# A change to a kernel

A Trainium2 kernel in Tile for eight cores. Each change is traced through the code before it is run; then its result is given, and at the end why.

## The inputs

From the reference program:

~~~python
kernel_name = 'mk_seq_preln_d1_jaxref_r4_785af5'
~~~

The reference program's inputs, by name, type and shape, before any split over the cores:

~~~text
L0_attn_x: bfloat16 [32, 512, 256]
L0_attn_Wq: bfloat16 [256, 256]
L0_attn_Wk: bfloat16 [256, 256]
L0_attn_Wv: bfloat16 [256, 256]
L0_attn_Wu: bfloat16 [256, 256]
L0_attn_bu: bfloat16 [256]
L0_ffn_W_r: bfloat16 [256, 256]
L0_ffn_W_k: bfloat16 [256, 256]
L0_ffn_W_v: bfloat16 [256, 256]
L0_ffn_mu_r: bfloat16 [256]
L0_ffn_mu_k: bfloat16 [256]
~~~

## The kernel

This version passes the check below.

~~~python
import numpy as np
from concourse import bass, mybir
BF = mybir.dt.bfloat16
F32 = mybir.dt.float32
ACT = mybir.ActivationFunctionType
ALU = mybir.AluOpType
NB = 4
T = 512
C = 256
NCORES = 8
ND = 2
RC_MAX = 1e25
RC_MIN = 1e-30
def input_shard_spec():
    return {"L0_attn_x": (("core_a", "core_b", "hbm"), None, None)}
def _np_bf16(a):
    return a.astype(mybir.dt.np(BF))
def kernel(tc, ins, outs):
    nc = tc.nc
    x_d = ins["L0_attn_x"]
    out_d = outs[0]
    half = 128
    theta = (1.0 / 10000.0 ** (np.arange(half, dtype=np.float32) / np.float32(half))).astype(np.float32)
    ang = theta[:, None] * np.arange(T, dtype=np.float32)[None, :]
    cs_np = np.stack([np.cos(ang), np.sin(ang)], axis=1).astype(np.float32)
    cs_d = nc.inline_tensor(_np_bf16(cs_np.reshape(128, 2 * T)), name="rope_cs")
    id_d = nc.inline_tensor(_np_bf16(np.eye(128, dtype=np.float32)), name="ident")
    aug_d = nc.inline_tensor(_np_bf16(np.stack([np.zeros((4, 4 * T)), np.ones((4, 4 * T))]).astype(np.float32)), name="aug")
    ET = mybir.EngineType
    from contextlib import ExitStack
    with ExitStack() as es:
        const = es.enter_context(tc.tile_pool(name="const", bufs=1))
        wk = es.enter_context(tc.tile_pool(name="wk", bufs=2))
        wk4 = es.enter_context(tc.tile_pool(name="wk4", bufs=5))
        wkp = es.enter_context(tc.tile_pool(name="wkp", bufs=10))
        ps_s = es.enter_context(tc.tile_pool(name="ps_s", bufs=3, space=bass.MemoryType.PSUM))
        ps_av = es.enter_context(tc.tile_pool(name="ps_av", bufs=1, space=bass.MemoryType.PSUM))
        ps_m = es.enter_context(tc.tile_pool(name="ps_m", bufs=1, space=bass.MemoryType.PSUM))
        every = const.tile([128, 2 * NB - 2, NCORES, 2 * C], BF, name="every")
        evl = [const.tile([128, NCORES, C + (2 if i == 2 else 0)], BF, name=f"evl{i}") for i in range(4)]
        main = es.enter_context(ExitStack())
        cc_ = main.enter_context(tc.collective(replica_groups=[list(range(8))],
                                               shared_outs=[every[:]] + [e[:] for e in evl], sems=2 * NB + 2))
        engines = {ET.PE, ET.Activation, ET.DVE, ET.Pool, ET.SP}
        main.enter_context(tc.manual_schedule(engines=engines))
        def mt(shape, dt, name):
            return ps_m.tile(shape, dt, tag="m", name=name)
        def st_(shape, dt, name):
            return ps_s.tile(shape, dt, tag="s", name=name)
        xt = [const.tile([128, 4, C], BF, name=f"x{b}") for b in range(NB)]
        ident = const.tile([128, 128], BF, name="identb")
        cs = const.tile([128, 2, T], BF, name="cs")
        def load_x(b, t0, t1, eng):
            eng.dma_start(out=xt[b][:, t0:t1, :],
                              in_=x_d[b, 128 * t0:128 * t1].rearrange("(a p) c -> p a c", p=128))
        def load_w(name, perm, eng):
            w = const.tile([128, 2, C], BF, name="w_" + name)
            src = ins[name]
            pat = "(p a) c -> p a c" if perm else "(a p) c -> p a c"
            eng.dma_start(out=w[:], in_=src[:, :].rearrange(pat, a=2))
            return w
        load_x(0, 0, 2, nc.sync)
        w_q = load_w("L0_attn_Wq", True, nc.scalar)
        load_x(0, 2, 4, nc.sync)
        nc.scalar.dma_start(out=ident[:], in_=id_d[:, :])
        nc.sync.dma_start(out=cs[:].rearrange("p a t -> p (a t)"), in_=cs_d[:, :])
        w_k = load_w("L0_attn_Wk", True, nc.scalar)
        w_v = load_w("L0_attn_Wv", False, nc.scalar)
        load_x(1, 0, 4, nc.sync)
        late = {}
        for key, name in (("r", "L0_ffn_W_r"), ("u", "L0_attn_Wu"), ("k", "L0_ffn_W_k"), ("v", "L0_ffn_W_v")):
            late[key] = load_w(name, False, nc.sync)
        mhalf = const.tile([128, 4], F32, name="mhalf")
        nc.gpsimd.memset(mhalf[:], -0.5)
        mu = const.tile([128, 2, 2], F32, name="mu")
        bu = const.tile([128, C], F32, name="bu")
        bub = const.tile([128, C], BF, name="bub")
        avg = const.tile([128, 128], BF, name="avg")
        qk = [const.tile([128, 4, 2, T], BF, name=f"qk{i}") for i in range(2)]
        va = [const.tile([128, 4, 16, 17], BF, name=f"va{i}") for i in range(2)]
        nc.vector.memset(qk[0][:].rearrange("p a b t -> p (a b t)").bitcast(F32), 0.0)
        nc.gpsimd.memset(va[0][:, :, :, 16:17], 1.0)
        def late_loads():
            for b in range(2, NB):
                load_x(b, 0, 4, nc.sync)
            nc.gpsimd.dma_start(out=mu[:, 0, :], in_=ins["L0_ffn_mu_r"][:].rearrange("(a p) -> p a", p=128))
            nc.gpsimd.dma_start(out=mu[:, 1, :], in_=ins["L0_ffn_mu_k"][:].rearrange("(a p) -> p a", p=128))
            nc.gpsimd.dma_start(out=bu[:], in_=ins["L0_attn_bu"][:].unsqueeze(0).broadcast_to([128, C]))
            nc.gpsimd.memset(qk[1][:].rearrange("p a b t -> p (a b t)").bitcast(F32), 0.0)
            nc.gpsimd.memset(va[1][:, :, :, 16:17], 1.0)
            nc.gpsimd.memset(avg[:], 1.0 / 128)
            nc.gpsimd.tensor_copy(bub[:], bu[:])
        def transpose_w(w, p):
            for cc in range(2):
                for dd in range(2):
                    nc.tensor.transpose(p[:, cc, dd * 128:(dd + 1) * 128], w[:, dd, cc * 128:(cc + 1) * 128], ident[:])
        def wt_tile(name):
            return const.tile([128, 2, C], BF, name="wt_" + name)
        ffw = {}
        def ffn_u():
            p = mt([128, 2, C], BF, "pw")
            transpose_w(late["u"], p)
            ffw["u"] = wt_tile("u")
            nc.vector.tensor_copy(ffw["u"][:], p[:])
        def ffn_plain(key):
            p = mt([128, 2, C], BF, "pw")
            transpose_w(late[key], p)
            ffw[key] = wt_tile("f" + key)
            nc.vector.tensor_copy(ffw[key][:], p[:])
        def fold_mu(key, i):
            a, bb = (w_q, w_k) if i == 0 else (w_v, late["u"])
            nc.gpsimd.tensor_tensor(out=a[:], in0=ffw[key][:], in1=mu[:, i, :].unsqueeze(2).broadcast_to([128, 2, C]), op=ALU.mult)
            nc.gpsimd.tensor_tensor(out=bb[:], in0=ffw[key][:], in1=a[:], op=ALU.subtract)
            ffw[key + "a"], ffw[key + "b"] = a, bb
        def ffn_v():
            p = mt([128, 2, C], BF, "pw")
            transpose_w(late["v"], p)
            ffw["v"] = wt_tile("v2")
            nc.vector.tensor_scalar_mul(ffw["v"][:], p[:], 0.5)
        def ln_stats(src, n):
            st = wk4.tile([128, n, 6], F32, tag=f"st{n}", name="st")
            mv = wk4.tile([128, n, 2], F32, tag=f"mv{n}", name="mv")
            rs = wk4.tile([128, n], F32, tag=f"rs{n}", name="rs")
            for i in range(n):
                nc.vector.bn_stats(out=st[:, i, :], in_=src[:, i, :])
            for i in range(n):
                nc.vector.bn_aggr(out=mv[:, i, :], in_=st[:, i, :])
            nc.vector.tensor_scalar(out=rs[:], in0=mv[:, :, 1], scalar1=1e-5, scalar2=None, op0=ALU.add)
            nc.gpsimd.tensor_tensor(out=rs[:], in0=rs[:], in1=mhalf[:, :n], op=ALU.pow)
            return mv, rs
        def ln_apply(src, n, out, mv, rs):
            for i in range(n):
                nc.vector.tensor_scalar(out=out[:, i, :], in0=src[:, i, :], scalar1=mv[:, i, 0:1],
                                        scalar2=rs[:, i:i + 1], op0=ALU.subtract, op1=ALU.mult)
        rcs = const.tile([128, 4 * NB, 2, 8, 1], F32, name="rcs")
        state = {}
        xnT = [None] * NB
        xb = [None] * NB
        def pre_stats(b, h):
            state[("mv", h)] = ln_stats(xt[b][:, 2 * h:2 * h + 2, :], 2)
        def pre_apply(b):
            xn = wk.tile([128, 4, C], BF, tag="xn", name="xn")
            state["xn"] = xn
            for h in range(2):
                ln_apply(xt[b][:, 2 * h:2 * h + 2, :], 2, xn[:, 2 * h:2 * h + 2, :], *state[("mv", h)])
        def pre_xb(b, t0):
            if t0 == 0:
                xb[b] = wk.tile([128, 4, C], F32, tag="xb", name="xb")
            for t in range(t0, t0 + 2):
                nc.gpsimd.tensor_tensor(out=xb[b][:, t, :], in0=xt[b][:, t, :], in1=bu[:], op=ALU.add)
        def pre_xnT(b):
            xn = state["xn"]
            p = mt([128, 2, T], BF, "pxt")
            for cc in range(2):
                for t in range(4):
                    nc.tensor.transpose(p[:, cc, t * 128:(t + 1) * 128], xn[:, t, cc * 128:(cc + 1) * 128], ident[:])
            xnT[b] = wk.tile([128, 2, T], BF, tag="xnT", name="xnT")
            nc.vector.tensor_copy(xnT[b][:], p[:])
        def proj(b, w_i, e, p, t0, t1):
            wt = (wt_q, wt_k)[w_i]
            wtv = wt[:].rearrange("p a (e d) -> p a e d", e=2)
            for cc in range(2):
                nc.tensor.matmul(p, lhsT=wtv[:, cc, e, :], rhs=xnT[b][:, cc, t0:t1], start=(cc == 0), stop=(cc == 1))
        def pre_proj(b, w_i, e):
            if e == 0:
                state[("tt", w_i)] = wk.tile([128, 4, T], BF, tag="ropet", name="ropet")
            p = mt([128, T], F32, "pqk")
            proj(b, w_i, e, p[:], 0, T)
            eo = wk.tile([128, T], BF, tag="eo", name="eo")
            nc.vector.tensor_copy(eo[:], p[:])
            state[("eo", w_i, e)] = eo
        def pre_cs(w_i, e, eng):
            eng.tensor_tensor(out=state[("tt", w_i)][:, 2 * e:2 * e + 2, :],
                              in0=state[("eo", w_i, e)][:].unsqueeze(1).broadcast_to([128, 2, T]), in1=cs[:], op=ALU.mult)
        def rope(b, w0, w1, eng_re, eng_im, tt, t0, t1, tag, q2=None):
            n = t1 - t0
            pool = wk if tag == "f" else const
            re = pool.tile([128, w1 - w0, n], BF, tag="re" + tag, name="re")
            im = pool.tile([128, w1 - w0, n], BF, tag="im" + tag, name="im")
            eng_re.tensor_tensor(out=re[:], in0=tt[:, :, 0, :], in1=tt[:, :, 3, :], op=ALU.subtract)
            eng_im.tensor_tensor(out=im[:], in0=tt[:, :, 1, :], in1=tt[:, :, 2, :], op=ALU.add)
            for g in range(4):
                for r, (t_, q_) in enumerate(((re, nc.sync), (im, q2 or nc.sync))):
                    q_.dma_start(out=qk[b % 2][r:128:4, g, w0:w1, t0:t1], in_=t_[32 * g:32 * g + 32, :, :])
        def pre_v(b, tp, p=None, eng=None):
            if p is None:
                p = mt([128, 2, C], F32, "pv")
            for t in range(2):
                tok = (2 * tp + t) * 128
                for cc in range(2):
                    nc.tensor.matmul(p[:, t, :], lhsT=xnT[b][:, cc, tok:tok + 128], rhs=wt_v[:, cc, :],
                                     start=(cc == 0), stop=(cc == 1))
            if eng is None:
                nc.vector.tensor_copy(va[b % 2][:, 2 * tp:2 * tp + 2, :, 0:16],
                                      p[:].rearrange("p t (h d) -> p t h d", d=16))
            else:
                nc.scalar.copy(va[b % 2][:, 2 * tp:2 * tp + 2, :, 0:16],
                               p[:].rearrange("p t (h d) -> p t h d", d=16))
        x2T = [None] * NB
        def post_at(u):
            at = state[("attn", u)]
            p = mt([128, 2, 256], BF, "pat")
            for cc in range(2):
                for t in range(2):
                    nc.tensor.transpose(p[:, cc, t * 128:(t + 1) * 128], at[:, t, cc * 128:(cc + 1) * 128], ident[:])
            atT = wk.tile([128, 2, 256], BF, tag="atT", name="atT")
            nc.vector.tensor_copy(atT[:], p[:])
            state[("atT", u)] = atT
        def post_wu(u):
            b, qh = divmod(u, 2)
            atT = state[("atT", u)]
            p2 = mt([128, 2, C], F32, "pwu")
            for t in range(2):
                for cc in range(2):
                    nc.tensor.matmul(p2[:, t, :], lhsT=atT[:, cc, t * 128:(t + 1) * 128], rhs=ffw["u"][:, cc, :],
                                     start=(cc == 0), stop=(cc == 1))
            x1 = wk.tile([128, 2, C], F32, tag="x1", name="x1")
            nc.vector.tensor_tensor(out=x1[:], in0=p2[:], in1=xb[b][:, 2 * qh:2 * qh + 2, :], op=ALU.add)
            state[("x1", u)] = x1
        def post_stats(u):
            state["mv2"] = ln_stats(state[("x1", u)], 2)
        def post_apply(u):
            x2n = wk.tile([128, 2, C], BF, tag="x2n", name="x2n")
            ln_apply(state[("x1", u)], 2, x2n, *state["mv2"])
            state["x2n"] = x2n
        def post_x2T(u):
            b, qh = divmod(u, 2)
            x2n = state["x2n"]
            p = mt([128, 2, 256], BF, "px2")
            for cc in range(2):
                for t in range(2):
                    nc.tensor.transpose(p[:, cc, t * 128:(t + 1) * 128], x2n[:, t, cc * 128:(cc + 1) * 128], ident[:])
            if qh == 0:
                x2T[b] = wk.tile([128, 2, 2 + T], BF, tag="x2T", name="x2T")
                nc.vector.memset(x2T[b][:, :, 0:2], 0.0)
            o = 2 + 256 * qh
            xx = x2T[b]
            nc.vector.tensor_copy(xx[:, :, o:o + 256], p[:])
            dx = wk.tile([128, 2, 256], BF, tag="dx", name="dx")
            xp = xx[:, :, o - 1:o + 255]
            nc.vector.tensor_tensor(out=dx[:], in0=xx[:, :, o:o + 256], in1=xp, op=ALU.subtract)
            xk = wk.tile([128, 2, 256], BF, tag="xk", name="xk")
            xr = wk.tile([128, 2, 256], BF, tag="xr", name="xr")
            state[("xk", u)], state[("xr", u)] = xk, xr
            state["dx"] = dx
        def post_mix(u, eng_r):
            b, qh = divmod(u, 2)
            o = 2 + 256 * qh
            xp, dx, xk, xr = x2T[b][:, :, o - 1:o + 255], state["dx"], state[("xk", u)], state[("xr", u)]
            for cc in range(2):
                nc.vector.scalar_tensor_tensor(out=xk[:, cc, :], in0=dx[:, cc, :], scalar=mu[:, 1, cc:cc + 1],
                                               in1=xp[:, cc, :], op0=ALU.mult, op1=ALU.add)
            if eng_r is None:
                return
            if eng_r is nc.vector:
                for cc in range(2):
                    nc.vector.scalar_tensor_tensor(out=xr[:, cc, :], in0=dx[:, cc, :], scalar=mu[:, 0, cc:cc + 1],
                                                   in1=xp[:, cc, :], op0=ALU.mult, op1=ALU.add)
                return
            nc.gpsimd.tensor_tensor(out=xr[:], in0=dx[:], in1=mu[:, 0, :].unsqueeze(2).broadcast_to([128, 2, 256]),
                                    op=ALU.mult)
            nc.gpsimd.tensor_tensor(out=xr[:], in0=xr[:], in1=xp, op=ALU.add)
        def post_k(u):
            xk = state[("xk", u)]
            p = mt([128, 2, 256], F32, "pk")
            for f in range(2):
                for cc in range(2):
                    nc.tensor.matmul(p[:, f, :], lhsT=ffw["k"][:, cc, f * 128:(f + 1) * 128],
                                     rhs=xk[:, cc, :], start=(cc == 0), stop=(cc == 1))
            ks = wk.tile([128, 2, 256], BF, tag="ks", name="ks")
            rk = wk.tile([128, 2, 256], BF, tag="rk", name="rk")
            nc.vector.tensor_scalar_max(rk[:], p[:], 0.0)
            nc.vector.tensor_tensor(out=ks[:], in0=rk[:], in1=rk[:], op=ALU.mult)
            state[("ks", u)] = ks
        def post_r(u):
            xr = state[("xr", u)]
            p2 = mt([128, 2, C], F32, "pr")
            for t in range(2):
                for cc in range(2):
                    nc.tensor.matmul(p2[:, t, :], lhsT=xr[:, cc, 128 * t:128 * t + 128], rhs=ffw["r"][:, cc, :],
                                     start=(cc == 0), stop=(cc == 1))
            state["zr"] = p2
        def post_tanh(u):
            th = wk.tile([128, 2, C], F32, tag="th", name="th")
            nc.scalar.activation(th[:], state["zr"][:], ACT.Tanh, scale=0.5)
            state[("th", u)] = th
        def post_v2(u, y_eng=nc.gpsimd):
            b, qh = divmod(u, 2)
            ks, th, x1 = state[("ks", u)], state[("th", u)], state[("x1", u)]
            p = mt([128, 2, C], F32, "pv2")
            for t in range(2):
                for f in range(2):
                    nc.tensor.matmul(p[:, t, :], lhsT=ks[:, f, t * 128:(t + 1) * 128], rhs=ffw["v"][:, f, :],
                                     start=(f == 0), stop=(f == 1))
            o = wk.tile([128, 2, C], F32, tag="o", name="o")
            nc.vector.scalar_tensor_tensor(out=o[:], in0=th[:], scalar=1.0, in1=p[:], op0=ALU.add, op1=ALU.mult)
            y = wk.tile([128, 2 * C], BF, tag="y", name="y")
            (y_eng or nc.vector).tensor_tensor(out=y[:], in0=o[:].rearrange("p a c -> p (a c)"),
                                    in1=x1[:].rearrange("p a c -> p (a c)"), op=ALU.add)
            if y_eng is None:
                return y
            cc_.remote_dma_broadcast_einops(every[:, u], y[:], remote_sem=cc_.sems[u], repeat="R p f -> S p R f")
        def store(u):
            b, qh = divmod(u, 2)
            cc_.wait_inc(cc_.sems[u], 16, acquire=[every[:, u]])
            store_rows(u)
        def store_rows(u):
            b, qh = divmod(u, 2)
            for t in range(2):
                o0 = qh * 256 + t * 128
                nc.sync.dma_start(
                    out=out_d[:, o0:o0 + 128, :].rearrange("(r b) p c -> b p r c", b=NB)[b],
                    in_=every[:, u, :, t * C:(t + 1) * C])
        NSLOT = 8 * 2 * NB
        order = [(g, kp) for g in range(4) for kp in range(2)]
        order0 = [(g, kp) for kp in range(2) for g in range(4)]
        def gk(k):
            return order0[k] if k < 8 and not state.get("redo") else order[k % 8]
        s_tiles = {}
        p_tiles = {}
        LAST = NSLOT - 16
        def split(k):
            return k >= LAST and not state.get("redo")
        def emit_S(k):
            u, i = divmod(k, 8)
            b, qh = divmod(u, 2)
            g, kp = gk(k)
            if split(k):
                sub, g = divmod(k - LAST, 4)
                q0 = sub * 128
                tl = [st_([128, 2, 4, 128], F32, "s") for _ in range(2)]
                for kc in range(4):
                    for j in range(4):
                        nc.tensor.matmul(tl[j // 2][:, j % 2, kc, :],
                                         lhsT=qk[b % 2][32 * j:32 * j + 32, g, 1, kc * 128:(kc + 1) * 128],
                                         rhs=qk[b % 2][32 * j:32 * j + 32, g, 0, q0:q0 + 128],
                                         start=(kc == 0), stop=(kc == 3), skip_group_check=True)
                s_tiles[k] = tl
                return
            tl = [st_([128, 2, 2, 256], F32, "s") for _ in range(2)]
            for kl in range(2):
                for j in range(4):
                    kc = 2 * kp + kl
                    nc.tensor.matmul(tl[j // 2][:, j % 2, kl, :],
                                     lhsT=qk[b % 2][32 * j:32 * j + 32, g, 1, kc * 128:(kc + 1) * 128],
                                     rhs=qk[b % 2][32 * j:32 * j + 32, g, 0, qh * 256:(qh + 1) * 256],
                                     start=(kl == 0), stop=(kl == 1), skip_group_check=True)
            s_tiles[k] = tl
        def emit_exp(k, h):
            p = wkp.tile([128, 2, 2, 256], BF, tag="p", name="p")
            if split(k):
                p = p[:].rearrange("p j a q -> p j (a q)").rearrange("p j (c q) -> p j c q", c=4)
                nc.scalar.activation(p, s_tiles[k][h][:], ACT.Exp, scale=0.25)
            else:
                nc.scalar.activation(p[:], s_tiles[k][h][:], ACT.Exp, scale=0.25)
            p_tiles[(k, h)] = p
        def emit_AV(k, hh):
            u, i = divmod(k, 8)
            b, qh = divmod(u, 2)
            g, kp = gk(k)
            if split(k):
                sub, g = divmod(k - LAST, 4)
                if g % 2 == 0 and hh == 0:
                    full = state["avf"] = ps_av.tile([128, 512], F32, tag="av", name="av")
                    state["av"] = full[:, 0:136].rearrange("p (h d) -> p h d", d=17)
                    if g == 0:
                        state[("attn7", sub)] = wk.tile([128, C], BF, tag="attn", name="attn7")
                av = state["av"]
                p = p_tiles.pop((k, hh))
                for jj in range(2):
                    j = 2 * hh + jj
                    for kc in range(4):
                        nc.tensor.matmul(av[:, 4 * (g % 2) + j, :], lhsT=p[:, jj, kc, :], rhs=va[b % 2][:, kc, 4 * g + j, :],
                                         start=(g % 2, j, kc) == (0, 0, 0), stop=(g % 2, j, kc) == (1, 3, 3),
                                         skip_group_check=True)
                if (g % 2, hh) == (1, 1):
                    rc = rcs[:, 2 * u + g // 2, sub % 2]
                    nc.vector.reciprocal(rc, av[:, :, 16:17])
                    hb = (g // 2) * 128
                    nc.vector.tensor_tensor(
                        out=state[("attn7", sub)][:, hb:hb + 128].rearrange("p (h d) -> p h d", d=16),
                        in0=av[:, :, 0:16], in1=rc.broadcast_to([128, 8, 16]), op=ALU.mult)
                return
            if (g % 2, kp, hh) == (0, 0, 0):
                full = state["avf"] = ps_av.tile([128, 512], F32, tag="av", name="av")
                state["av"] = full[:, 0:272].rearrange("p (t h d) -> p t h d", t=2, d=17)
                if g == 0:
                    state[("attn", u)] = wk.tile([128, 2, C], BF, tag="attn", name="attn")
            av = state["av"]
            p = p_tiles.pop((k, hh))
            for jj in range(2):
                j = 2 * hh + jj
                for kl in range(2):
                    for t in range(2):
                        first = (g % 2, kp, j, kl, t) == (0, 0, 0, 0, 0)
                        last = (g % 2, kp, j, kl, t) == (1, 1, 3, 1, 1)
                        nc.tensor.matmul(av[:, t, 4 * (g % 2) + j, :], lhsT=p[:, jj, kl, t * 128:(t + 1) * 128],
                                         rhs=va[b % 2][:, 2 * kp + kl, 4 * g + j, :], start=first, stop=last,
                                         skip_group_check=True)
            if (g % 2, kp, hh) == (1, 1, 1):
                rc = rcs[:, 2 * u + g // 2]
                nc.vector.reciprocal(rc, av[:, :, :, 16:17])
                hb = (g // 2) * 128
                nc.vector.tensor_tensor(
                    out=state[("attn", u)][:, :, hb:hb + 128].rearrange("p t (h d) -> p t h d", d=16),
                    in0=av[:, :, :, 0:16], in1=rc.broadcast_to([128, 2, 8, 16]), op=ALU.mult)
        def keep_clock(n):
            for _ in range(n):
                nc.tensor.matmul(state["avf"][:, 272:512], lhsT=ident[:], rhs=wt_q[:, 0, 0:240], start=False, stop=False,
                                 skip_group_check=True)
        av_plan = {k: [(k - 1, 0), (k - 1, 1)] for k in range(1, NSLOT + 1)}
        for k, src in ((3, ()), (4, ()), (5, (4,)), (6, (5,)), (7, (2, 3)), (8, (6, 7))):
            av_plan[k] = [(i, h) for i in src for h in range(2)]
        B7 = NB - 1
        def tt_(shape, dt, name):
            return wk.tile(shape, dt, tag=name, name=name)
        def l_at(t, ccs, eng):
            if ("atT7", t) not in state:
                state[("atT7", t)] = tt_([128, 2, 128], BF, "atT")
            p = mt([128, len(ccs), 128], BF, "pat")
            for i, cc in enumerate(ccs):
                nc.tensor.transpose(p[:, i, :], state[("attn7", t)][:, cc * 128:(cc + 1) * 128], ident[:])
            eng(state[("atT7", t)][:, ccs[0]:ccs[-1] + 1, :], p[:])
        def l_wu(t):
            p = mt([128, C], F32, "pwu")
            for cc in range(2):
                nc.tensor.matmul(p[:], lhsT=state[("atT7", t)][:, cc, :], rhs=ffw["u"][:, cc, :], start=(cc == 0), stop=(cc == 1))
            x1 = state[("x17", t)] = const.tile([128, 1, C], F32, name=f"x1q{t}")
            nc.vector.tensor_tensor(out=x1[:, 0, :], in0=p[:], in1=xb[B7][:, t, :], op=ALU.add)
        def l_stats(t):
            state[("ln7", t)] = ln_stats(state[("x17", t)], 1)
        def tail_wu(t, cc):
            if cc == 0:
                pw = state["pw7"] = st_([128, C], F32, "pwu")
                nc.tensor.matmul(pw[:], lhsT=ident[:], rhs=xt[B7][:, t, :], start=True, stop=False)
                nc.tensor.matmul(pw[:], lhsT=avg[:], rhs=bub[:], start=False, stop=False)
            nc.tensor.matmul(state["pw7"][:], lhsT=state[("atT7", t)][:, cc, :], rhs=ffw["u"][:, cc, :], start=False, stop=(cc == 1))
        def tail_stats(t):
            x1 = state[("x17", t)] = const.tile([128, 1, C], F32, name=f"x1q{t}")
            state[("ln7", t)] = ln_stats(state["pw7"][:].unsqueeze(1), 1)
            nc.scalar.copy(x1[:, 0, :], state["pw7"][:])
        def l_apply(t):
            x2n = state[("x2n7", t)] = tt_([128, 1, C], BF, "x2n")
            ln_apply(state[("x17", t)], 1, x2n, *state[("ln7", t)])
        def l_x2T(t, eng, alloc=mt):
            p = alloc([128, 2, 128], BF, "px2")
            for cc in range(2):
                nc.tensor.transpose(p[:, cc, :], state[("x2n7", t)][:, 0, cc * 128:(cc + 1) * 128], ident[:])
            ot = 2 + 128 * t
            if t == 0:
                x2T[B7] = wk.tile([128, 2, 2 + T], BF, tag="x2T", name="x2T")
                nc.vector.memset(x2T[B7][:, :, 0:2], 0.0)
            eng(x2T[B7][:, :, ot:ot + 128], p[:])
        def l_mix(t):
            ot = 2 + 128 * t
            xx = x2T[B7]
            dx = tt_([128, 2, 128], BF, "dx")
            xp = xx[:, :, ot - 1:ot + 127]
            nc.vector.tensor_tensor(out=dx[:], in0=xx[:, :, ot:ot + 128], in1=xp, op=ALU.subtract)
            xk = state[("xk7", t)] = tt_([128, 2, 128], BF, "xk")
            for cc in range(2):
                nc.vector.scalar_tensor_tensor(out=xk[:, cc, :], in0=dx[:, cc, :], scalar=mu[:, 1, cc:cc + 1],
                                               in1=xp[:, cc, :], op0=ALU.mult, op1=ALU.add)
            xr = state[("xr7", t)] = tt_([128, 2, 128], BF, "xr")
            nc.gpsimd.tensor_tensor(out=xr[:], in0=dx[:], in1=mu[:, 0, :].unsqueeze(2).broadcast_to([128, 2, 128]), op=ALU.mult)
            nc.gpsimd.tensor_tensor(out=xr[:], in0=xr[:], in1=xp, op=ALU.add)
        def l_km(t, alloc):
            p = alloc([128, C], F32, "pk7")
            for f in range(2):
                for cc in range(2):
                    nc.tensor.matmul(p[:, f * 128:(f + 1) * 128], lhsT=ffw["k"][:, cc, f * 128:(f + 1) * 128],
                                     rhs=state[("xk7", t)][:, cc, :], start=(cc == 0), stop=(cc == 1))
            rk = state[("rk7", t)] = tt_([128, 2, 128], BF, "rk")
            nc.vector.tensor_scalar_max(rk[:].rearrange("p a c -> p (a c)"), p[:], 0.0)
            l_sq(t)
        def l_rm(t, alloc):
            p = state[("zr7", t)] = alloc([128, C], F32, "pr7")
            for cc in range(2):
                nc.tensor.matmul(p[:], lhsT=state[("xr7", t)][:, cc, :], rhs=ffw["r"][:, cc, :], start=(cc == 0), stop=(cc == 1))
        def l_k(t, alloc=mt, tail=False):
            ot = 2 + 128 * t
            p = alloc([128, C], F32, "pk7")
            for f in range(2):
                for i, (w, sh) in enumerate((("ka", 0), ("kb", 1))):
                    for cc in range(2):
                        nc.tensor.matmul(p[:, f * 128:(f + 1) * 128], lhsT=ffw[w][:, cc, f * 128:(f + 1) * 128],
                                         rhs=x2T[B7][:, cc, ot - sh:ot - sh + 128], start=(i + cc == 0), stop=(i + cc == 2))
            rk = state[("rk7", t)] = tt_([128, 2, 128], BF, "rk")
            if tail:
                nc.scalar.activation(rk[:].rearrange("p a c -> p (a c)"), p[:], ACT.Relu)
            else:
                nc.vector.tensor_scalar_max(rk[:].rearrange("p a c -> p (a c)"), p[:], 0.0)
                l_sq(t)
        def l_sq(t):
            ks = state[("ks7", t)] = tt_([128, 2, 128], BF, "ks")
            nc.vector.tensor_tensor(out=ks[:], in0=state[("rk7", t)][:], in1=state[("rk7", t)][:], op=ALU.mult)
        def l_r(t, alloc=mt):
            ot = 2 + 128 * t
            p = state[("zr7", t)] = alloc([128, C], F32, "pr7")
            for i, (w, sh) in enumerate((("ra", 0), ("rb", 1))):
                for cc in range(2):
                    nc.tensor.matmul(p[:], lhsT=x2T[B7][:, cc, ot - sh:ot - sh + 128], rhs=ffw[w][:, cc, :],
                                     start=(i + cc == 0), stop=(i + cc == 2))
        def l_tanh(t):
            th = state[("th7", t)] = tt_([128, C], F32, "th")
            nc.scalar.activation(th[:], state[("zr7", t)][:], ACT.Tanh, scale=0.5)
        yl = [None] * 4
        def l_v2(t, y_eng, alloc=mt):
            pv2 = alloc([128, C], F32, "pv2")
            for f in range(2):
                nc.tensor.matmul(pv2[:], lhsT=state[("ks7", t)][:, f, :], rhs=ffw["v"][:, f, :], start=(f == 0), stop=(f == 1))
            oo = tt_([128, C], F32, "o")
            nc.vector.scalar_tensor_tensor(out=oo[:], in0=state[("th7", t)][:], scalar=1.0, in1=pv2[:], op0=ALU.add, op1=ALU.mult)
            if yl[t] is None:
                yl[t] = tt_([128, C], BF, "y")
            state[("y7", t)] = y_eng.tensor_tensor(out=yl[t][:, 0:C], in0=oo[:], in1=state[("x17", t)][:, 0, :], op=ALU.add)
            cc_.remote_dma_broadcast_einops(evl[t][:], yl[t][:], remote_sem=cc_.sems[2 * NB - 2 + t], repeat="R p f -> S p R f")
        def l_store(t):
            cc_.wait_inc(cc_.sems[2 * NB - 2 + t], 16, acquire=[evl[t][:]])
            return store_last(t)
        def store_last(t):
            return nc.sync.dma_start(out=out_d[:, t * 128:(t + 1) * 128, :].rearrange("(r b) p c -> b p r c", b=NB)[B7],
                                     in_=evl[t][:, :, 0:C])
        lim = const.tile([128, 4], F32, name="lim")
        def range_limits(i0, i1, c):
            rcf = rcs[:, i0:i1].rearrange("p u t h o -> p (u t h o)")
            nc.vector.tensor_reduce(out=lim[:, c:c + 1], in_=rcf, axis=mybir.AxisListType.X, op=ALU.max)
            nc.vector.tensor_reduce(out=lim[:, c + 1:c + 2], in_=rcf, axis=mybir.AxisListType.X, op=ALU.min)
        def range_flag():
            over = tt_([128, 1], F32, "over")
            flag = tt_([128, 1], BF, "flag")
            hi = tt_([128, 1], F32, "lhi")
            lo = tt_([128, 1], F32, "llo")
            nc.vector.tensor_tensor(out=hi[:], in0=lim[:, 0:1], in1=lim[:, 2:3], op=ALU.max)
            nc.vector.tensor_tensor(out=lo[:], in0=lim[:, 1:2], in1=lim[:, 3:4], op=ALU.min)
            nc.vector.tensor_scalar(out=over[:], in0=hi[:], scalar1=RC_MAX, scalar2=None, op0=ALU.is_gt)
            nc.vector.scalar_tensor_tensor(out=flag[:], in0=lo[:], scalar=RC_MIN, in1=over[:], op0=ALU.is_lt, op1=ALU.max)
            state["flag"] = flag
        def flag_mean(eng):
            pf = ps_av.tile([128, 2], F32, tag="av", name="pflag")
            nc.tensor.matmul(pf[:, 0:1], lhsT=avg[:], rhs=state["flag"][:], start=True, stop=True)
            eng(yl[2][:, C:C + 2], pf[:, 0:1].broadcast_to([128, 2]))
        jobs = {}
        jobs = {}
        def at(k, pos, fn):
            jobs.setdefault((k, pos), []).append(fn)
        def run(k, pos):
            for f in jobs.get((k, pos), []):
                f()
        for u in range(2 * NB - 2):
            k0 = 8 * (u + 1)
            if u < 2 * NB - 3:
                v2 = (13, "b", post_v2) if u < 2 * NB - 4 else (11, "a", post_v2)
                steps = ((1, "a", post_at), (2, "a", post_wu), (2, "b", post_stats), (4, "a", post_apply), (5, "a", post_x2T),
                         (5, "b", lambda u: post_mix(u, nc.gpsimd)), (7, "a", post_k), (8, "a", post_r), (8, "t", post_tanh),
                         v2, (15, "b", store))
            else:
                steps = ((1, "a", post_at), (2, "a", post_wu), (2, "b", post_stats), (3, "b", post_apply), (5, "a", post_x2T),
                         (5, "b", lambda u: post_mix(u, nc.gpsimd)), (7, "a", post_k), (8, "a", post_r), (8, "t", post_tanh),
                         (10, "a", post_v2), (13, "b", store))
            for s_, pos, fn in steps:
                at(min(k0 + s_, NSLOT + 1), pos, lambda u=u, fn=fn: fn(u))
        at(45, "b", lambda: fold_mu("r", 0))
        at(50, "b", lambda: fold_mu("k", 1))
        cp = nc.vector.tensor_copy
        pool = nc.gpsimd
        for t, plan in enumerate((
                ((53, "b", "at"), (54, "b", "wu"), (55, "b", "ap"), (57, "b", "xT"), (57, "b", "mx"), (59, "a", "k"), (60, "a", "r"),
                 (60, "t", "th"), (62, "a", "v2"), (65, "b", "st")),
                ((57, "a", "at"), (58, "b", "wu"), (59, "b", "ap"), (61, "b", "xT"), (61, "b", "mx"), (63, "a", "k"), (63, "b", "r"),
                 (63, "t", "th")),
                ((61, "a", "at"), (62, "b", "wu")))):
            for k, pos, what in plan:
                at(k, pos, {"at": lambda t=t: l_at(t, (0, 1), cp), "wu": lambda t=t: (l_wu(t), l_stats(t)),
                            "ap": lambda t=t: l_apply(t), "xT": lambda t=t: l_x2T(t, cp), "k": lambda t=t: l_km(t, mt if t == 0 else st_), "mx": lambda t=t: l_mix(t),
                            "r": lambda t=t: l_rm(t, mt if t == 0 else st_), "th": lambda t=t: l_tanh(t), "v2": lambda t=t: l_v2(t, pool),
                            "st": lambda t=t: l_store(t)}[what])
        at(57, "b", lambda: range_limits(0, 4 * NB - 4, 0))
        at(63, "b", lambda: l_at(3, (0,), cp))
        at(63, "b", lambda: l_apply(2))
        at(1, "b", late_loads)
        at(2, "a", ffn_v)
        at(3, "a", lambda: ffn_plain("r"))
        at(7, "a", ffn_u)
        at(8, "a", lambda: ffn_plain("k"))
        at(7, "b", lambda: pre_xb(0, 0))
        at(8, "b", lambda: pre_xb(0, 2))
        for b in range(1, NB):
            k0 = 16 * (b - 1)
            d = 1 if b == 1 else 0
            at(k0 + 2 if b == 1 else k0 - 2, "b", lambda b=b: pre_stats(b, 0))
            at(k0 + 2 if b == 1 else k0, "b", lambda b=b: pre_stats(b, 1))
            at(k0 + 3 if b == 1 else k0 + 1, "b", lambda b=b: pre_apply(b))
            at(k0 + 3 + d, "a", lambda b=b: pre_xnT(b))
            for s_, pos, w_i, e, eng in ((4 + d, "a", 1, 0, nc.gpsimd), (6, "a", 1, 1, nc.gpsimd),
                                         (9, "b", 0, 0, nc.gpsimd), (11, "a", 0, 1, nc.vector)):
                at(k0 + s_, pos, lambda b=b, w_i=w_i, e=e: pre_proj(b, w_i, e))
                at(k0 + s_, "b", lambda w_i=w_i, e=e, eng=eng: pre_cs(w_i, e, eng))
            at(k0 + 7, "b", lambda b=b: rope(b, 1, 2, nc.gpsimd, nc.gpsimd, state[("tt", 1)][:].unsqueeze(1), 0, T, "f"))
            at(k0 + 11, "b", lambda b=b: rope(b, 0, 1, nc.gpsimd, nc.gpsimd, state[("tt", 0)][:].unsqueeze(1), 0, T, "f"))
            at(k0 + 12, "a", lambda b=b: pre_v(b, 0))
            at(k0 + 14, "a", lambda b=b: pre_v(b, 1))
            at(k0 + 15, "b", lambda b=b: pre_xb(b, 0))
            at(k0 + 17, "b", lambda b=b: pre_xb(b, 2))
        pq = st_([128, 2, C], BF, "pwq")
        transpose_w(w_q, pq)
        wt_q = wt_tile("q")
        nc.scalar.copy(wt_q[:], pq[:])
        pk_ = st_([128, 2, C], BF, "pwk")
        transpose_w(w_k, pk_)
        wt_k = wt_tile("k")
        nc.scalar.copy(wt_k[:], pk_[:])
        wt_v = wt_tile("v")
        xnT[0] = wk.tile([128, 2, T], BF, tag="xnT", name="xnT")
        xn0 = wk.tile([128, 4, C], BF, tag="xn", name="xn")
        mvs = [ln_stats(xt[0][:, 2 * h:2 * h + 2, :], 2) for h in range(2)]
        def half_xnT(h):
            ln_apply(xt[0][:, 2 * h:2 * h + 2, :], 2, xn0[:, 2 * h:2 * h + 2, :], *mvs[h])
            p = mt([128, 2, 256], BF, "pxt")
            for cc in range(2):
                for t in range(2):
                    nc.tensor.transpose(p[:, cc, t * 128:(t + 1) * 128], xn0[:, 2 * h + t, cc * 128:(cc + 1) * 128], ident[:])
            nc.vector.tensor_copy(xnT[0][:, :, 256 * h:256 * h + 256], p[:])
        def half_proj(h, w_i, alloc, tt, via_act=True):
            for e in range(2):
                pp = alloc[e]([128, 256], F32, "pqk")
                proj(0, w_i, e, pp[:], 256 * h, 256 * h + 256)
                src = pp
                if via_act:
                    src = wk.tile([128, 256], BF, tag="eoh", name="eoh")
                    nc.scalar.copy(src[:], pp[:])
                nc.vector.tensor_tensor(out=tt[:, 2 * e:2 * e + 2, :], in0=src[:].unsqueeze(1).broadcast_to([128, 2, 256]),
                                        in1=cs[:, :, 256 * h:256 * h + 256], op=ALU.mult)
        def second_half(w_i, alloc, via_act, q2=None):
            tt = wk.tile([128, 1, 4, 256], BF, tag="ropet", name="tth1")
            half_proj(1, w_i, alloc, tt[:, 0], via_act)
            rope(0, w_i, w_i + 1, nc.vector, nc.vector, tt, 256, 512, "h1", q2=q2)
        half_xnT(0)
        tt0 = wk.tile([128, 2, 4, 256], BF, tag="ropet", name="tth0")
        half_proj(0, 0, (st_, st_), tt0[:, 0])
        half_proj(0, 1, (st_, st_), tt0[:, 1])
        rope(0, 0, 2, nc.vector, nc.vector, tt0, 0, 256, "h0", q2=nc.gpsimd)
        half_xnT(1)
        pv = st_([128, 2, C], BF, "pwv")
        transpose_w(w_v, pv)
        nc.scalar.copy(wt_v[:], pv[:])
        second_half(1, (st_, mt), True, q2=nc.gpsimd)
        emit_S(0)
        emit_exp(0, 0)
        emit_exp(0, 1)
        pre_v(0, 0)
        at(0, "b", lambda: pre_v(0, 1))
        at(1, "a", lambda: second_half(0, (mt, mt), False))
        for k in range(NSLOT + 2):
            if k + 1 < NSLOT:
                emit_S(k + 1)
                emit_exp(k + 1, 0)
            run(k, "a")
            for w in av_plan.get(k, ()):
                emit_AV(*w)
                if w[1] == 0 and k >= 44:
                    keep_clock(ND)
            run(k, "b")
            run(k, "t")
            if k + 1 < NSLOT:
                emit_exp(k + 1, 1)
        yl[2] = tt_([128, C + 2], BF, "y")
        def av_(shape, dt, name):
            return ps_av.tile(shape, dt, tag="av", name=name)
        tail_wu(3, 0)
        l_x2T(2, nc.scalar.copy, st_)
        range_limits(4 * NB - 4, 4 * NB, 2)
        l_at(3, (1,), cp)
        l_v2(1, pool, st_)
        tail_wu(3, 1)
        tail_stats(3)
        range_flag()
        l_k(2, st_, True)
        l_sq(2)
        l_r(2, st_)
        l_tanh(2)
        flag_mean(cp)
        l_apply(3)
        l_v2(2, nc.vector, av_)
        l_x2T(3, nc.scalar.copy)
        l_k(3, st_, True)
        l_r(3, st_)
        l_tanh(3)
        l_sq(3)
        l_v2(3, nc.vector)
        l_store(1)
        st2 = l_store(2)
        tc.add_manual_dep(st2.ins, state[("y7", 3)].ins.name,
                          mybir.DependencyInfo(mybir.DependencyClass.Sync, mybir.DependencyReason.DATA),
                          reason="the last broadcast takes the DMA engines first")
        l_store(3)
        unsafe = tt_([1, 1], F32, "unsafe")
        unsafe_i = tt_([1, 1], mybir.dt.int32, "unsafe_i")
        nc.vector.tensor_reduce(out=unsafe[:], in_=evl[2][0:1, :, C], axis=mybir.AxisListType.X, op=ALU.max)
        nc.vector.tensor_scalar(out=unsafe_i[:], in0=unsafe[:], scalar1=128.0, scalar2=None, op0=ALU.mult)
        main.close()
        redo_rv = nc.values_load(unsafe_i[0:1, 0:1], engines=[ET.PE, ET.Activation, ET.DVE, ET.Pool, ET.SP],
                                 min_val=0, max_val=NCORES * 128)
        with tc.If(redo_rv > 0):
            with ExitStack() as slow:
                cc2 = slow.enter_context(tc.collective(replica_groups=[list(range(8))],
                                                       shared_outs=[every[:]] + [e[:] for e in evl], sems=1))
                slow.enter_context(tc.manual_schedule(engines=engines))
                state["redo"] = True
                for b in range(NB):
                    q = qk[b % 2]
                    pre_stats(b, 0)
                    pre_stats(b, 1)
                    pre_apply(b)
                    pre_xnT(b)
                    for w_i in (1, 0):
                        for e in range(2):
                            pre_proj(b, w_i, e)
                            pre_cs(w_i, e, nc.vector)
                        rope(b, w_i, w_i + 1, nc.vector, nc.vector, state[("tt", w_i)][:].unsqueeze(1), 0, T, "f")
                    pre_v(b, 0)
                    pre_v(b, 1)
                    pre_xb(b, 0)
                    pre_xb(b, 2)
                    aug = [aug_d[i].rearrange("p (g t) -> p g t", g=4) for i in range(2)]
                    nc.sync.dma_start(out=q[2:128:32, :, 1, :], in_=aug[0])
                    mx = wk.tile([128, 4, 4, 4], F32, tag="mx", name="mx")
                    for t in range(4):
                        for g in range(4):
                            for j in range(4):
                                p = mt([128, T], F32, "pmx")
                                nc.tensor.matmul(p[:], lhsT=q[32 * j:32 * j + 32, g, 0, t * 128:(t + 1) * 128],
                                                 rhs=q[32 * j:32 * j + 32, g, 1, :], start=True, stop=True)
                                nc.vector.tensor_reduce(out=mx[:, t, g, j:j + 1], in_=p[:], axis=mybir.AxisListType.X,
                                                        op=ALU.max)
                    nm = wk.tile([128, 64], BF, tag="nm", name="nm")
                    nc.vector.tensor_scalar_mul(nm[:], mx[:].rearrange("p t g j -> p (t g j)"), -1.0)
                    pn = mt([64, 128], BF, "pnm")
                    nc.tensor.transpose(pn[:], nm[:], ident[:])
                    nmT = wk.tile([64, 128], BF, tag="nmT", name="nmT")
                    nc.vector.tensor_copy(nmT[:], pn[:])
                    for t in range(4):
                        for g in range(4):
                            nc.sync.dma_start(out=q[2:128:32, g, 0, t * 128:(t + 1) * 128],
                                              in_=nmT[16 * t + 4 * g:16 * t + 4 * g + 4, :])
                    nc.sync.dma_start(out=q[2:128:32, :, 1, :], in_=aug[1])
                    for u in (2 * b, 2 * b + 1):
                        for k in range(8 * u, 8 * u + 8):
                            emit_S(k)
                            for h in range(2):
                                emit_exp(k, h)
                            for h in range(2):
                                emit_AV(k, h)
                        post_at(u)
                        post_wu(u)
                        post_stats(u)
                        post_apply(u)
                        post_x2T(u)
                        post_mix(u, nc.vector)
                        post_k(u)
                        post_r(u)
                        post_tanh(u)
                        yy = post_v2(u, None)
                        if u < 2 * NB - 2:
                            cc2.remote_dma_broadcast_einops(every[:, u], yy[:], remote_sem=cc2.sems[0], repeat="R p f -> S p R f")
                        else:
                            for t in range(2):
                                e = evl[2 * (u % 2) + t]
                                w = e.shape[2]
                                yt = wk.tile([128, w], BF, tag="y", name="yl")
                                if w > C:
                                    nc.vector.memset(yt[:], 0.0)
                                nc.vector.tensor_copy(yt[:, 0:C], yy[:, t * C:(t + 1) * C])
                                cc2.remote_dma_broadcast_einops(e[:], yt[:], remote_sem=cc2.sems[0], repeat="R p f -> S p R f")
                cc2.wait_inc(cc2.sems[0], 16 * (2 * NB + 2), acquire=[every[:]] + [e[:] for e in evl])
                for u in range(2 * NB - 2):
                    store_rows(u)
                for t in range(4):
                    store_last(t)
~~~

## The check

Each version is built for the chip and then run in the instruction-level simulator with its race detector on. The run must end, and the outputs must be finite and agree with the reference within bounds. A version can fail by a data race, a semaphore race, a deadlock, NaN or inf, wrong values, a read of memory that it has not written, or a refusal by the build. The simulator fills memory that was never written with NaN and refuses most reads of bytes that still belong to an earlier tile. Tile gives a tile its slot at its first write; tiles of one tag take their slots in the order in which the code first writes them, while other ready work may be reordered; a deadlock over slots is found when the kernel is built. The race detector takes semaphore waits and drains, with what follows from them, as order. Queue order serves between TensorE's matmuls and transposes, except in the row-tile case below; on another engine it does not order a compute instruction's write after an earlier compute instruction's read, whatever the distance. It also counts as data races, when nothing orders them, two engines on one PSUM bank and 32-partition quadrant, reads included; two matmuls from different row tiles of one tiling mode into one bank and quadrant; and two Pool instructions in which different Q7 cores both read or both write the same 16 partitions, the cores being counted from each operand's start partition. A wait on an engine's compute instruction covers its earlier compute instructions. Most reads of SBUF or PSUM bytes last written under another tensor's name are refused, padding included.

## Change 1, to the kernel above

~~~diff
--- before.py
+++ after.py
@@ -125,8 +125,7 @@
                 nc.vector.bn_stats(out=st[:, i, :], in_=src[:, i, :])
             for i in range(n):
                 nc.vector.bn_aggr(out=mv[:, i, :], in_=st[:, i, :])
-            nc.vector.tensor_scalar(out=rs[:], in0=mv[:, :, 1], scalar1=1e-5, scalar2=None, op0=ALU.add)
-            nc.gpsimd.tensor_tensor(out=rs[:], in0=rs[:], in1=mhalf[:, :n], op=ALU.pow)
+            nc.gpsimd.scalar_tensor_tensor(out=rs[:], in0=mv[:, :, 1], scalar=1e-5, in1=mhalf[:, :n], op0=ALU.add, op1=ALU.pow)
             return mv, rs
         def ln_apply(src, n, out, mv, rs):
             for i in range(n):
@@ -268,9 +267,7 @@
                     nc.tensor.matmul(p[:, f, :], lhsT=ffw["k"][:, cc, f * 128:(f + 1) * 128],
                                      rhs=xk[:, cc, :], start=(cc == 0), stop=(cc == 1))
             ks = wk.tile([128, 2, 256], BF, tag="ks", name="ks")
-            rk = wk.tile([128, 2, 256], BF, tag="rk", name="rk")
-            nc.vector.tensor_scalar_max(rk[:], p[:], 0.0)
-            nc.vector.tensor_tensor(out=ks[:], in0=rk[:], in1=rk[:], op=ALU.mult)
+            nc.vector.scalar_tensor_tensor(out=ks[:], in0=p[:], scalar=0.0, in1=p[:], op0=ALU.max, op1=ALU.mult)
             state[("ks", u)] = ks
         def post_r(u):
             xr = state[("xr", u)]
@@ -470,14 +467,12 @@
                 for cc in range(2):
                     nc.tensor.matmul(p[:, f * 128:(f + 1) * 128], lhsT=ffw["k"][:, cc, f * 128:(f + 1) * 128],
                                      rhs=state[("xk7", t)][:, cc, :], start=(cc == 0), stop=(cc == 1))
-            rk = state[("rk7", t)] = tt_([128, 2, 128], BF, "rk")
-            nc.vector.tensor_scalar_max(rk[:].rearrange("p a c -> p (a c)"), p[:], 0.0)
-            l_sq(t)
+            l_sq(t, p)
         def l_rm(t, alloc):
             p = state[("zr7", t)] = alloc([128, C], F32, "pr7")
             for cc in range(2):
                 nc.tensor.matmul(p[:], lhsT=state[("xr7", t)][:, cc, :], rhs=ffw["r"][:, cc, :], start=(cc == 0), stop=(cc == 1))
-        def l_k(t, alloc=mt, tail=False):
+        def l_k(t, alloc=mt):
             ot = 2 + 128 * t
             p = alloc([128, C], F32, "pk7")
             for f in range(2):
@@ -485,15 +480,11 @@
                     for cc in range(2):
                         nc.tensor.matmul(p[:, f * 128:(f + 1) * 128], lhsT=ffw[w][:, cc, f * 128:(f + 1) * 128],
                                          rhs=x2T[B7][:, cc, ot - sh:ot - sh + 128], start=(i + cc == 0), stop=(i + cc == 2))
-            rk = state[("rk7", t)] = tt_([128, 2, 128], BF, "rk")
-            if tail:
-                nc.scalar.activation(rk[:].rearrange("p a c -> p (a c)"), p[:], ACT.Relu)
-            else:
-                nc.vector.tensor_scalar_max(rk[:].rearrange("p a c -> p (a c)"), p[:], 0.0)
-                l_sq(t)
-        def l_sq(t):
+            l_sq(t, p)
+        def l_sq(t, p):
             ks = state[("ks7", t)] = tt_([128, 2, 128], BF, "ks")
-            nc.vector.tensor_tensor(out=ks[:], in0=state[("rk7", t)][:], in1=state[("rk7", t)][:], op=ALU.mult)
+            nc.vector.scalar_tensor_tensor(out=ks[:].rearrange("p a c -> p (a c)"), in0=p[:], scalar=0.0, in1=p[:],
+                                           op0=ALU.max, op1=ALU.mult)
         def l_r(t, alloc=mt):
             ot = 2 + 128 * t
             p = state[("zr7", t)] = alloc([128, C], F32, "pr7")
@@ -675,18 +666,16 @@
         tail_wu(3, 1)
         tail_stats(3)
         range_flag()
-        l_k(2, st_, True)
-        l_sq(2)
+        l_k(2, st_)
         l_r(2, st_)
         l_tanh(2)
         flag_mean(cp)
         l_apply(3)
         l_v2(2, nc.vector, av_)
         l_x2T(3, nc.scalar.copy)
-        l_k(3, st_, True)
+        l_k(3, st_)
         l_r(3, st_)
         l_tanh(3)
-        l_sq(3)
         l_v2(3, nc.vector)
         l_store(1)
         st2 = l_store(2)
~~~

### Trace

1. The hunks in order.
   - Hunk 1, `ln_stats`: the DVE `tensor_scalar` and the Pool `tensor_tensor` become one `nc.gpsimd.scalar_tensor_tensor` reading `mv[:, :, 1]` and `mhalf[:, :n]` and writing `rs`.
   - Hunk 2, `post_k`: tag `rk` goes; one DVE `scalar_tensor_tensor` reads `p` twice and writes `ks`. `p` is an `mt` tile, in PSUM.
   - Hunk 3, `l_km`: tile `rk` goes and `l_sq(t, p)` is called. `l_k` loses `tail`.
   - Hunk 4, `l_k` and `l_sq`: the ACT Relu goes; `l_sq` runs the fused form on `p` from `mt` or `st_`.
   - Hunk 5, the tail: the separate `l_sq(2)` and `l_sq(3)` calls go.

2. Hunk 1, data. The new instruction computes (var + 1e-5) pow mhalf. `mhalf` holds -0.5 from `nc.gpsimd.memset(mhalf[:], -0.5)`, so the result is 1/sqrt(var + eps), as before. `mv[:, :, 1]` is [128, n] with a step of 2 fp32, `mhalf[:, :n]` is [128, n], and `rs` is [128, n]. With n = 2 in `pre_stats` and n = 1 in `l_stats` and `tail_stats`, the shapes match. `mhalf` is four wide, so `:n` stays inside.

3. Hunk 1, order. `mv` is written by the DVE `bn_aggr` and now read by Pool. Is that edge covered? Tile tracks reads after writes on tiles and generates the semaphores, so Pool waits on DVE. `mv` comes from `wk4` with 5 slots per tag; its readers are now Pool and the DVE `ln_apply`, and the slot release depends on all accessors. `rs` is first written by Pool instead of DVE, still before its reader `ln_apply`. All three operands start at partition 0, so each Q7 core stays on its own 16 partitions. No race arises here.

4. Hunk 1, engine. Does Pool take a `scalar_tensor_tensor`? All operands are in SBUF, including `tail_stats`, where only `bn_stats` on DVE reads the PSUM tile `state["pw7"]`. The PSUM ban on Pool is therefore not touched. The Trainium skill does not say whether this opcode exists on Pool. The kernel's own usage is informative: in `post_mix`, the vector branch uses `nc.vector.scalar_tensor_tensor`, while the Pool branch does the same arithmetic with two `nc.gpsimd.tensor_tensor` calls. `l_mix` does likewise. No printed line of the passing version issues `scalar_tensor_tensor` on Pool. This is an open risk of refusal and is not settled by the code.

5. Hunk 2, operands. `p = mt([128, 2, 256], F32, "pk")`, and `mt` allocates from `ps_m`, which has `space=bass.MemoryType.PSUM`. The new line has `in0=p[:]` and `in1=p[:]`. Both are full [128, 2, 256] tensor inputs from the same 2 KiB bank; the scalar is the immediate 0.0. Is an instruction with two PSUM tensor inputs allowed? The Trainium skill's page "PSUM — Partial Sum Buffer" states that a VectorE instruction may take at most one tensor input from PSUM, and that with two the chip reads the second as zeros without an error. The exceptions there are pointer scalars and the MATCH_VALUE_LOAD pairs, and this is neither. That both inputs are the same tile makes no exception. The operand form is not legal.

6. What that does numerically, if nothing stops it on the way. The intended value is max(p, 0) * p, which equals relu(p) squared. With `in1` read as zero the result is max(p, 0) * 0 = 0, so `ks` is zero, `post_v2` adds (1 + tanh) * 0 and y becomes x1. The channel-mix contribution would vanish from every output row. The values would be finite.

7. Other DVE instructions of the passing version, checked for the same form. `post_wu` has `in0=p2[:]` in PSUM and `in1=xb[...]` in SBUF. `post_v2` has `in0=th[:]` in SBUF and `in1=p[:]` in PSUM. The normalisation in `emit_AV` has `in0=av` in PSUM and `in1=rc` in SBUF. The old `post_k` staged `rk` in SBUF before squaring. Each of them has at most one PSUM tensor input; the new line has two.

8. Hunks 3 and 4. `l_km` for t = 0 passes an `mt` tile [128, 256] F32; for t = 1 it passes an `st_` tile. `l_k` for t = 2 and 3 passes `st_` tiles. `l_sq` reads `p[:]` in both `in0` and `in1`, so the same illegal form occurs at four more calls. Shapes: `ks` is [128, 2, 128], flattened to [128, 256], matching `p`. The output is SBUF bf16, so the PSUM write-dtype rule is not involved.

9. Hunk 4, removal of the ACT Relu. For t = 2 and 3, `p` was released after an ACT read and is now released after a DVE read. Can `st_` slots lock? In the tail `st_` has 3 slots; the `l_k(2)` tile is read immediately by `l_sq`, before `l_r(2)` takes its tile. `l_sq(3)` moves ahead of `l_r(3)`; it needs only the `l_k(3)` matmuls. No cycle closes.

10. Hunk 5, names. `state[("rk7", t)]` has no remaining reader, and `l_sq` is called only with two arguments after the change. `l_k(2, st_)` and `l_k(3, st_)` fit the new signature. `state[("ks7", t)]` is written before `l_v2(t, ...)` reads it. `ks` keeps its tag, with two slots of `wk`. Nothing dangles, and SBUF use only shrinks with `rk` gone.

11. Weighing. No race, semaphore or slot fault was found. Two operand questions remain: Pool `scalar_tensor_tensor` in `ln_stats`, which is traced first because `mvs` is built in the prologue, and DVE `scalar_tensor_tensor` with two PSUM inputs in `post_k` and `l_sq`. The second breaks a stated hardware rule on every schedule. A check of operands before execution would stop the kernel at the build; only if it were let through would zeros in `ks` show as wrong values. The forecast is a refusal by the build, with wrong values next.

Verdict before the run: the build refuses it (chance of passing: 9 in 100).

### Result

The version was refused by the build.

~~~text
ValueError: I-188: Engine Pool is invalid for TensorScalarPtr instruction. Must be DVE. A scalar_tensor_tensor runs only on the Vector engine (DVE), and the compiler refuses the program. Use nc.vector.scalar_tensor_tensor
~~~

## Why change 1 failed

Another version passed the same check. Against the failing version (the hunks that bear on the fault; 4 others are left out):

~~~diff
--- before.py
+++ after.py
@@ -125,7 +125,8 @@
                 nc.vector.bn_stats(out=st[:, i, :], in_=src[:, i, :])
             for i in range(n):
                 nc.vector.bn_aggr(out=mv[:, i, :], in_=st[:, i, :])
-            nc.gpsimd.scalar_tensor_tensor(out=rs[:], in0=mv[:, :, 1], scalar=1e-5, in1=mhalf[:, :n], op0=ALU.add, op1=ALU.pow)
+            nc.vector.tensor_scalar(out=rs[:], in0=mv[:, :, 1], scalar1=1e-5, scalar2=None, op0=ALU.add)
+            nc.gpsimd.tensor_tensor(out=rs[:], in0=rs[:], in1=mhalf[:, :n], op=ALU.pow)
             return mv, rs
         def ln_apply(src, n, out, mv, rs):
             for i in range(n):
@@ -267,7 +268,9 @@
                     nc.tensor.matmul(p[:, f, :], lhsT=ffw["k"][:, cc, f * 128:(f + 1) * 128],
                                      rhs=xk[:, cc, :], start=(cc == 0), stop=(cc == 1))
             ks = wk.tile([128, 2, 256], BF, tag="ks", name="ks")
-            nc.vector.scalar_tensor_tensor(out=ks[:], in0=p[:], scalar=0.0, in1=p[:], op0=ALU.max, op1=ALU.mult)
+            rk = wk.tile([128, 2, 256], BF, tag="rk", name="rk")
+            nc.vector.tensor_scalar_max(rk[:], p[:], 0.0)
+            nc.vector.tensor_tensor(out=ks[:], in0=rk[:], in1=rk[:], op=ALU.mult)
             state[("ks", u)] = ks
         def post_r(u):
             xr = state[("xr", u)]
@@ -467,12 +470,14 @@
                 for cc in range(2):
                     nc.tensor.matmul(p[:, f * 128:(f + 1) * 128], lhsT=ffw["k"][:, cc, f * 128:(f + 1) * 128],
                                      rhs=state[("xk7", t)][:, cc, :], start=(cc == 0), stop=(cc == 1))
-            l_sq(t, p)
+            rk = state[("rk7", t)] = tt_([128, 2, 128], BF, "rk")
+            nc.vector.tensor_scalar_max(rk[:].rearrange("p a c -> p (a c)"), p[:], 0.0)
+            l_sq(t)
         def l_rm(t, alloc):
             p = state[("zr7", t)] = alloc([128, C], F32, "pr7")
             for cc in range(2):
                 nc.tensor.matmul(p[:], lhsT=state[("xr7", t)][:, cc, :], rhs=ffw["r"][:, cc, :], start=(cc == 0), stop=(cc == 1))
-        def l_k(t, alloc=mt):
+        def l_k(t, alloc=mt, tail=False):
             ot = 2 + 128 * t
             p = alloc([128, C], F32, "pk7")
             for f in range(2):
@@ -480,11 +485,15 @@
                     for cc in range(2):
                         nc.tensor.matmul(p[:, f * 128:(f + 1) * 128], lhsT=ffw[w][:, cc, f * 128:(f + 1) * 128],
                                          rhs=x2T[B7][:, cc, ot - sh:ot - sh + 128], start=(i + cc == 0), stop=(i + cc == 2))
-            l_sq(t, p)
-        def l_sq(t, p):
+            rk = state[("rk7", t)] = tt_([128, 2, 128], BF, "rk")
+            if tail:
+                nc.scalar.activation(rk[:].rearrange("p a c -> p (a c)"), p[:], ACT.Relu)
+            else:
+                nc.vector.tensor_scalar_max(rk[:].rearrange("p a c -> p (a c)"), p[:], 0.0)
+                l_sq(t)
+        def l_sq(t):
             ks = state[("ks7", t)] = tt_([128, 2, 128], BF, "ks")
-            nc.vector.scalar_tensor_tensor(out=ks[:].rearrange("p a c -> p (a c)"), in0=p[:], scalar=0.0, in1=p[:],
-                                           op0=ALU.max, op1=ALU.mult)
+            nc.vector.tensor_tensor(out=ks[:], in0=state[("rk7", t)][:], in1=state[("rk7", t)][:], op=ALU.mult)
         def l_r(t, alloc=mt):
             ot = 2 + 128 * t
             p = state[("zr7", t)] = alloc([128, C], F32, "pr7")
@@ -497,9 +506,15 @@
             nc.scalar.activation(th[:], state[("zr7", t)][:], ACT.Tanh, scale=0.5)
         yl = [None] * 4
         def l_v2(t, y_eng, alloc=mt):
+            l_pv(t, alloc)
+            l_y(t, y_eng)
+        def l_pv(t, alloc):
             pv2 = alloc([128, C], F32, "pv2")
             for f in range(2):
                 nc.tensor.matmul(pv2[:], lhsT=state[("ks7", t)][:, f, :], rhs=ffw["v"][:, f, :], start=(f == 0), stop=(f == 1))
+            state[("pv7", t)] = pv2
+        def l_y(t, y_eng):
+            pv2 = state[("pv7", t)]
             oo = tt_([128, C], F32, "o")
             nc.vector.scalar_tensor_tensor(out=oo[:], in0=state[("th7", t)][:], scalar=1.0, in1=pv2[:], op0=ALU.add, op1=ALU.mult)
             if yl[t] is None:
~~~

The message rejects a Pool `TensorScalarPtr`, which it identifies as a `scalar_tensor_tensor`. The change adds exactly one call of that kind on Pool, in `ln_stats`: `nc.gpsimd.scalar_tensor_tensor(out=rs[:], in0=mv[:, :, 1], scalar=1e-5, in1=mhalf[:, :n], op0=ALU.add, op1=ALU.pow)`. The deciding rule comes from the message: this instruction runs only on the Vector engine. Shapes, memory and data order play no part, and every call of `ln_stats` would emit the same form.

In the kernel that passed, the work was split in two: a DVE `tensor_scalar` adds 1e-5, and a Pool `tensor_tensor` applies `ALU.pow`. `post_mix` and `l_mix` likewise use `nc.vector.scalar_tensor_tensor` on DVE and pairs of `nc.gpsimd.tensor_tensor` on Pool.

Hunk 1 of the repair restores that pair, which cures the fault. The new `post_k` and `l_sq` lines gave DVE two PSUM tensor inputs, `in0=p[:]` and `in1=p[:]`. The message does not report these. The PSUM page allows at most one, and hunks 2 to 4 restore the SBUF `rk` staging there; hunk 5 only splits `l_v2` in two. How the build treats that form alone is not run.

On a chip. The build refuses this version, so no program exists and nothing reaches a chip.

The trace in hindsight. The outcome was right, but its main cause was not the reported one. Step 11 placed the certain fault in the two-PSUM-input form; the message names the Pool instruction in `ln_stats`. Step 4 had found it, noting that no printed line of the passing version "issues `scalar_tensor_tensor` on Pool", but left it "an open risk of refusal"; the result settles that doubt as a refusal. Step 9 is false in "`l_sq(3)` moves ahead of `l_r(3)`; it needs only the `l_k(3)` matmuls": it also takes a `ks` slot of `wk`, which has 2. Step 4 is also false in saying that in `tail_stats` only `bn_stats` on DVE reads `state["pw7"]`: `nc.scalar.copy(x1[:, 0, :], state["pw7"][:])` reads it on ACT too, though its conclusion that Pool does not touch PSUM stands. Step 5 states the PSUM page's rule correctly, and the passing version does not have that second fault, since it squares `rk` from SBUF. Step 11's order between the two faults rested on a guess about the build.

To carry over. When two instructions are fused into one on another engine, check that the fused instruction exists on that engine: `scalar_tensor_tensor` runs only on DVE. When the fusion drops an SBUF staging tile, count the PSUM tensor inputs of the VectorE instruction.
